# A change to a kernel

A Trainium2 kernel in raw Bass. Each change is traced through the code before it is run; then its result is given, and at the end why.

## The inputs

From the reference program:

~~~python
kernel_name = 'mk_perceiver_d2_seqx_r8_098fa1'
~~~

The reference program's inputs, by name, type and shape:

~~~text
x: float32 [2, 32, 512]
ctx_4096: float32 [2, 512, 512]
L0_xattn_Wq: float32 [512, 4096]
L0_xattn_bq: float32 [4096]
L0_xattn_Wkv: float32 [512, 2048]
L0_xattn_bkv: float32 [2048]
L0_xattn_Wo: float32 [4096, 512]
L0_xattn_bo: float32 [512]
L0_attn_w_gate: float32 [1376, 512]
L0_attn_w_up: float32 [1376, 512]
L0_attn_w_down: float32 [512, 1376]
L0_ffn_w12: float32 [1024, 512]
L0_ffn_b12: float32 [1024]
L0_ffn_w3: float32 [512, 512]
L0_ffn_b3: float32 [512]
L1_xattn_Wq: float32 [512, 4096]
L1_xattn_Wk: float32 [512, 1024]
L1_xattn_Wv: float32 [512, 1024]
L1_xattn_Wo: float32 [4096, 512]
L1_xattn_q_norm_w: float32 [128]
L1_xattn_k_norm_w: float32 [128]
L1_attn_Wq: float32 [512, 512]
L1_attn_Wk: float32 [512, 128]
L1_attn_Wv: float32 [512, 128]
L1_attn_Wo: float32 [512, 512]
L1_ffn_W: float32 [512, 512]
L1_ffn_b: float32 [512]
~~~

## The kernel

This version passes the check below. Parts that the changes do not touch are left out, as marked.

~~~python
from contextlib import ExitStack
import numpy as np
import concourse.bass as bass
from concourse import mybir
F32 = mybir.dt.float32
F32R = mybir.dt.float32r
BF16 = mybir.dt.bfloat16
U32 = mybir.dt.uint32
ALU = mybir.AluOpType
ACT = mybir.ActivationFunctionType
AX = mybir.AxisListType.X
P = 128
B, L, D = 2, 32, 512
T = B * L
S = 512
KT = D // P
NH, NKV, HD = 32, 8, 128
G = NH // NKV
NP = NKV // 2
I1 = 1376
IT = -(-I1 // P)
KDROP = I1 // 2
HALF = I1 // 2
CW = HALF // 2
M2 = 512
AH, AKV, AD = 32, 8, 16
SCALE = 1.0 / float(np.sqrt(HD))
LN_EPS, RMS_EPS, BIT_EPS = 1e-5, 1e-6, 1e-5
# ... lines 29 to 34 stand in the diff
    def put(name, a):
        a = np.asarray(a)
        a = a if a.dtype == np.uint32 else np.ascontiguousarray(a, np.float32).view(np.uint32)
        full = np.zeros((P, a.shape[1]), np.uint32)
        full[:a.shape[0]] = a
        at[name] = (sum(c.shape[1] for c in cols), a.shape[1])
        cols.append(full)
    put("ident", np.eye(P))
# ... lines 43 to 47 left out
    ang = (np.arange(L, dtype=np.float32)[:, None] * inv[None, :]).astype(np.float32)
    put("cos", np.tile(np.cos(ang), (P // L, 1)))
    put("sin", np.tile(np.sin(ang), (P // L, 1)))
    q, k = np.arange(P)[:, None] % T, np.arange(T)[None, :]
    put("mask", np.where((q // L == k // L) & (q % L >= k % L), 0.0, NEG))
    put("block", np.kron(np.eye(8), np.ones((AD, 1))))
    return np.concatenate(cols, 1), at
def bank_plan():
    order = [("ctx", t) for t in range(8)] + [("rows",), ("x", 0)]
    order += [("Q", 0, 0), ("QT", 0, 0)]
    order += [("K", 0, 0, i) for i in range(4)] + [("V", 0, 0, i) for i in range(4)]
    gaps = (2, 2, 2, 1, 1)
    def attention(layer, p, fill, spread=gaps):
        out, n = [], 0
        for k in spread:
            out.append(fill[n:n + k])
            n += k
        out.append(fill[n:])
        return out
    loops = {}
    for p in range(NP):
        if p < NP - 1:
            fill = [("Q", 0, p + 1)] + [("K", 0, p + 1, i) for i in range(4)] + [("QT", 0, p + 1)]
            fill += [("V", 0, p + 1, i) for i in range(4)]
            loops[0, p] = attention(0, p, fill)
        else:
            fill = [("wg", t) for t in range(IT)] + [("wu", t) for t in range(IT)]
            loops[0, p] = attention(0, p, fill, (4, 4, 4, 3, 3))
        order += sum(loops[0, p], [])
    def context1(p):
        k, v, kt = [[(n, 1, p, i) for i in range(4)] for n in ("K", "V", "KT")]
# ... lines 79 to 98 stand in the diff
              L0_xattn_bo, L0_attn_w_gate, L0_attn_w_up, L0_attn_w_down, L0_ffn_w12, L0_ffn_b12, L0_ffn_w3,
              L0_ffn_b3, L1_xattn_Wq, L1_xattn_Wk, L1_xattn_Wv, L1_xattn_Wo, L1_xattn_q_norm_w,
              L1_xattn_k_norm_w, L1_attn_Wq, L1_attn_Wk, L1_attn_Wv, L1_attn_Wo, L1_ffn_W, L1_ffn_b, out):
    order, loops, search = bank_plan()
    use = {name: i for i, name in enumerate(order)}
    WQ, WO = (L0_xattn_Wq, L1_xattn_Wq), (L0_xattn_Wo, L1_xattn_Wo)
    with ExitStack() as stack:
        def sb(name, shape, dt=F32):
            return stack.enter_context(nc.sbuf_tensor(name, shape, dt))
        def ps(name, shape=(P, 512)):
# ... lines 109 to 118 stand in the diff
        def const(name, rows=P):
            o, n = at[name]
            return csts[0:rows, o:o + n]
        ident, ones = const("ident"), const("ones").broadcast_to([P, P])
        ctx_hi, ctx_lo = sb("ctx_hi", [P, KT, B * S], F32R), sb("ctx_lo", [P, KT, B * S], F32R)
        wk_in, wv_in = sb("wk_in", [P, KT, 2 * HD]), sb("wv_in", [P, KT, 2 * HD])
        wk_hi, wk_lo = sb("wk_hi", [P, KT, 2 * HD], F32R), sb("wk_lo", [P, KT, 2 * HD], F32R)
        wv_hi, wv_lo = sb("wv_hi", [P, KT, 2 * HD], F32R), sb("wv_lo", [P, KT, 2 * HD], F32R)
        wq_sb = sb("wq_sb", [P, KT, 8 * HD])
        wo_sb = sb("wo_sb", [P, 8, D])
        KLEN = S + L
        PAIR = 4 * KLEN + 8 * 2 * HD
        kv = sb("kv", [P, 3 * PAIR])
        late = sb("late", [P, IT * D + 4 * D])
        stage = sb("stage", [P, STG, D])
        work = sb("work", [P, 5184])
        rows = sb("rows", [P, P])
# ... lines 136 to 138 left out
        brow = sb("brow", [5, D])
        xres, xn = sb("xres", [T, D]), sb("xn", [T, D])
# ... lines 141 to 144 left out
        def kT_of(slot):
            return kv[:, base[slot]:base[slot] + 4 * KLEN].rearrange("p (j b k) -> p j b k", j=2, b=B)
        def v_of(slot):
            o = base[slot] + 4 * KLEN
            return kv[:, o:o + 8 * 2 * HD].rearrange("p (t n) -> p t n", t=8)
        gT = kv[:, PAIR:PAIR + KT * I1].rearrange("p (k i) -> p k i", k=KT)
        uT = late[:, 0:KT * I1].rearrange("p (k i) -> p k i", k=KT)
# ... lines 152 to 154 left out
        ctx_in = wo_sb
        aWq = late[:, 0:KT * D].rearrange("p (k n) -> p k n", k=KT)
        aWkv = late[:, KT * D:KT * D + KT * 256].rearrange("p (k n) -> p k n", k=KT)
        aWo = late[:, 3072:3072 + KT * D].rearrange("p (k n) -> p k n", k=KT)
        bW = late[:, 5120:5120 + KT * D].rearrange("p (k n) -> p k n", k=KT)
        Pr = work[:, 0:2 * KLEN].rearrange("p (r k) -> p r k", r=2)
        PT = work[:, 1088:1088 + 2 * 512].rearrange("p (r k g) -> p r k g", r=2, k=4)
        PTl = work[:, 2112:2112 + 256].rearrange("p (r g) -> p r g", r=2)
# ... lines 163 to 165 left out
        lat = work[:, 3904:3904 + 256]
        gs, up, mag = [work[0:T, i * I1:(i + 1) * I1] for i in range(3)]
        junk = work[0:T, 3 * I1:3 * I1 + HALF].bitcast(BF16)
        sT = knat[:, :, :].rearrange("p a b -> p (a b)")[:, 0:IT * T].rearrange("p (t n) -> p t n", t=IT)
# ... lines 170 to 184 left out
        bxT = free["bxT"].bitcast(BF16).rearrange("p (k n) -> p k n", k=KT)
        lsc = rows
        norms = [n for n in order if n[:2] in (("K", 1), ("Q", 1), ("LN", 1))]
        vl = work[0:L, 4160:5184].rearrange("p (r b n) -> p r b n", r=2, b=B)
        def bias_seed(pe, dst, r, **kw):
# ... lines 190 to 203 stand in the diff
        lo_done, rstd_done, krstd_done, pool_chain = [
            sem(n) for n in ("lo_done", "rstd_done", "krstd_done", "pool_chain")]
        negmax_done, probs_done, o_copied, x_done, xn_done, stat_done, dve_chain, w_read, exp_sum_read = [
            sem(n) for n in ("negmax_done", "probs_done", "o_copied", "x_done", "xn_done", "stat_done",
                             "dve_chain", "w_read", "exp_sum_read")]
        s_done, h_done, gu_read = sem("s_done"), sem("h_done"), sem("gu_read")
        rope_done, causal_max_done, causal_exp_done, causal_probs_done = [
# ... lines 211 to 232 stand in the diff
        @block.sync
        def _(sp):
            def load_kv(n):
                layer, p = n
                i = load_at[n]
                if i:
                    prev = kv_loads[i - 1]
                    if prev[0] == "lat":
                        full(sp, ("LN", 1, prev[1]))
                    else:
                        sp.wait_ge(lo_done, 2 * (splits.index(prev) + 1))
                        sp.wait_ge(hi_done, 2 * (splits.index(prev) + 1))
                c = slice(2 * HD * p, 2 * HD * (p + 1))
                if layer == 0:
                    wk, wv = L0_xattn_Wkv[:, c], L0_xattn_Wkv[:, NKV * HD + 2 * HD * p:NKV * HD + 2 * HD * (p + 1)]
                else:
                    wk, wv = L1_xattn_Wk[:, c], L1_xattn_Wv[:, c]
                sp.dma_start(wk_in[:, :, :], wk.rearrange("(k p) n -> p k n", p=P)).then_inc(d_wk, 16)
                sp.dma_start(wv_in[:, :, :], wv.rearrange("(k p) n -> p k n", p=P)).then_inc(d_wv, 16)
            def load_wq(layer, p):
                if (layer, p) != (0, 0):
                    full(sp, ("Q", layer, p - 1) if p else ("Q", 0, NP - 1))
                sp.dma_start(wq_sb[:, :, :], WQ[layer][:, 8 * HD * p:8 * HD * (p + 1)]
                             .rearrange("(k p) n -> p k n", p=P)).then_inc(d_wq, 16)
            def load_wo(layer, p):
                if (layer, p) == (0, 0):
                    full(sp, ("ctx", 7))
                elif p == 0:
                    sp.wait_ge(h_done, 1)
                else:
                    sp.wait_ge(w_done, layer * (NP + 2) + p)
                sp.dma_start(wo_sb[:, :, :], WO[layer][8 * HD * p:8 * HD * (p + 1), :]
                             .rearrange("(h p) n -> p h n", p=P)).then_inc(d_wo, 16)
            def load_stage(n):
                i = staged[n]
                kind, t = n
                if i >= STG:
                    full(sp, stage_order[i - STG])
                dst = stage[:, i % STG, :]
                if kind == "wd":
                    r = tile_rows(t)
                    dst = dst.rearrange("p (a n) -> p a n", a=4)[:, :, 0:r]
                    src = L0_attn_w_down[:, t * P:t * P + r].rearrange("(a p) n -> p a n", p=P)
                else:
                    w = {"wg": L0_attn_w_gate, "wu": L0_attn_w_up, "w12": L0_ffn_w12, "w3": L0_ffn_w3}[kind]
# ... lines 278 to 311 stand in the diff
                load_stage(n)
            load_kv((1, 2))
# ... lines 314 to 328 stand in the diff
        @block.tensor
        def _(pe):
            turn = [0]
            def take(name):
# ... lines 333 to 346 stand in the diff
                mm.then_inc(a_full, 1)
            def turn_x(n, src=None):
                a = take(n)
                src = xn if src is None else src
                for k in range(KT):
                    mm = pe.transpose(a[:, k * T:(k + 1) * T], src[0:T, k * P:(k + 1) * P], ident[0:T, 0:T])
                mm.then_inc(a_full, 1)
# ... lines 354 to 356 left out
            def queries(layer, p):
                pe.wait_ge(d_wq, 16 * (layer * NP + p + 1))
                if p == 0:
                    emptied(pe, ("x", 3 * layer))
                a = take(("Q", layer, p))
# ... lines 362 to 365 left out
                mm.then_inc(a_full, 1)
            def turn_queries(layer, p):
                emptied(pe, ("Q", layer, p))
                a = take(("QT", layer, p))
                for g in range(G):
                    mm = pe.transpose(a[:, g * P:(g + 1) * P], qnat[:, g * P:(g + 1) * P], ident)
                mm.then_inc(a_full, 1)
# ... lines 373 to 376 left out
            def thrice(dst, st, mv):
                for k in range(KT):
                    for n, (a, b) in enumerate(((0, 0), (0, 1), (1, 0))):
# ... lines 380 to 384 left out
            def keys0(p, i):
# ... lines 386 to 392 left out
                thrice(a[:, :], lambda n, k: (wk_hi, wk_lo)[n][:, k, j * HD:(j + 1) * HD],
                       lambda n, k: ctx_of(n, k, slice(b * S, (b + 1) * S))).then_inc(a_full, 1)
            def by_token(name, w, part):
# ... lines 396 to 402 left out
                mm.then_inc(a_full, 1)
            def turn_keys1(p, i):
# ... lines 405 to 408 left out
                mm.then_inc(a_full, 1)
            def latents(p):
# ... lines 411 to 418 left out
                mm.then_inc(a_full, 1)
            def turn_latents(p):
# ... lines 421 to 424 left out
                mm.then_inc(a_full, 1)
            def latent_scores(p):
# ... lines 427 to 432 left out
                mm.then_inc(a_full, 1)
            def ternary(r):
# ... lines 435 to 438 left out
                mm.then_inc(a_full, 1)
            def bit_scale():
                pe.wait_ge(b_w, 1)
                a = take(("bB",))
                pe.matmul(a[:, 0:1], ones, sm(60), start=True, stop=True).then_inc(a_full, 1)
            def weight_tile(name):
                kind, t = name
                i = staged[name]
                pe.wait_ge(d_st[i % STG], 16 * (i // STG + 1))
                r = P if kind in ("w12", "w3") else tile_rows(t)
# ... lines 449 to 455 left out
                mm.then_inc(a_full, 1)
            def general(name):
# ... lines 458 to 472 left out
                elif kind == "LT":
# ... lines 474 to 476 left out
                elif kind == "bW":
                    ternary(name[1])
                elif kind == "bB":
                    bit_scale()
                elif kind == "bb":
                    bias_seed(pe, take(name)[0:T, :], 4, start=True, stop=True).then_inc(a_full, 1)
                else:
                    weight_tile(name)
            def scores(layer, p, u):
                j, b = u // 2, u % 2
                n = unit(layer, p, u)
                slot = p % (3 if layer else 2)
                if u == 0:
                    emptied(pe, ("QT", layer, p))
                    if layer == 0:
                        emptied(pe, ("K", 0, p, 2))
                        emptied(pe, ("K", 0, p, 3))
# ... lines 494 to 499 left out
                mm = pe.matmul(bankS[:, n % 2, :], q, kT_of(slot)[:, j, b, 0:S], start=True, stop=True)
                mm.then_inc(scores_done, 1)
            def turn_probs(layer, p, u):
                n = unit(layer, p, u)
                pe.wait_ge(probs_done, n + 1)
# ... lines 505 to 514 stand in the diff
                slot = p % (3 if layer else 2)
                if u == 0:
                    emptied(pe, ("V", layer, p, 2))
                    emptied(pe, ("V", layer, p, 3))
                pe.wait_ge(pt_copied, n + 1)
                if n:
                    pe.wait_ge(o_copied, n)
                o = bankO[:, 0:P]
                c = slice(j * HD, (j + 1) * HD)
                for k in range(4):
# ... lines 525 to 551 stand in the diff
                f(1)
                outputs(layer, p, 0)
                turn_probs(layer, p, 1)
                scores(layer, p, 3)
                f(2)
                outputs(layer, p, 1)
                turn_probs(layer, p, 2)
                f(3)
# ... lines 560 to 568 stand in the diff
            a = take(("rows",))
            pe.transpose(a[:, 0:50], rows[0:50, :], ident[0:50, 0:50]).then_inc(a_full, 1)
            turn_norm(0)
            queries(0, 0)
            turn_queries(0, 0)
            for i in range(4):
                keys0(0, i)
            for i in range(4):
                by_token(("V", 0, 0, i), (wv_hi, wv_lo), 1)
            for p in range(NP):
                cross(0, p)
            turn_norm(1)
# ... lines 581 to 587 stand in the diff
                    for k in range(KT):
                        for h in range(2):
                            o = h * HALF + c * CW
                            mm = pe.matmul(dst[h * T:(h + 1) * T, c, 0:CW], xT[:, k, :], w[:, k, o:o + CW],
                                           start=(k == 0), stop=(k == KT - 1))
                mm.then_inc(s, 1)
            for name in search:
                general(name)
            pe.wait_ge(s_done, 1)
            for n, ts in enumerate((range(8), range(8, IT))):
                a = take(("sT", n))
                for t in ts:
                    r = tile_rows(t)
                    mm = pe.transpose(a[0:r, (t % 8) * T:(t % 8 + 1) * T], gs[:, t * P:t * P + r], ident[0:T, 0:T])
                mm.then_inc(a_full, 1)
            emptied(pe, ("sT", 0))
            emptied(pe, ("sT", 1))
            emptied(pe, ("wd", IT - 2))
            emptied(pe, ("wd", IT - 1))
            pe.wait_ge(w_read, 1)
            for t in range(IT):
                r, half = tile_rows(t), t % 2
                mm = pe.matmul(bankW[half * T:(half + 1) * T, :], sT[0:r, t, :], dT[0:r, t, :],
                               start=(t < 2), stop=(t >= IT - 2))
            mm.then_inc(w_done, 1)
            turn_norm(2)
            emptied(pe, ("x", 2))
            emptied(pe, ("w12", 7))
            emptied(pe, ("w12", 6))
            for h in range(2):
                bias_seed(pe, bankS[h * T:(h + 1) * T, 0, :], 1 + h, start=True, stop=False)
# ... lines 619 to 634 left out
            mm.then_inc(w_done, 1)
# ... lines 636 to 650 left out
            mm.then_inc(a_full, 1)
# ... lines 652 to 655 left out
            mm.then_inc(a_full, 1)
# ... lines 657 to 660 left out
            mm.then_inc(a_full, 1)
# ... lines 662 to 669 left out
            for n in range(2):
# ... lines 671 to 673 left out
                mm.then_inc(a_full, 1)
# ... lines 675 to 684 left out
            pe.wait_ge(o_copied, 8 * NP + 1)
# ... lines 686 to 692 left out
            mm.then_inc(w_done, 1)
# ... lines 694 to 701 left out
            mm.then_inc(a_full, 1)
        @block.scalar
        def _(act):
            def copy(name, dst, src, **kw):
                full(act, name)
                act.activation(dst, src, ACT.Copy).then_inc(empties(name), 1)
            def split_hi(layer, p):
                n = splits.index((layer, p))
                for part, (kind, src, dst, d) in enumerate((("K", wk_in, wk_hi, d_wk), ("V", wv_in, wv_hi, d_wv))):
                    act.wait_ge(d, 16 * (load_at[layer, p] + 1))
# ... lines 712 to 714 left out
                    act.activation(dst[:, :, :], src[:, :, :], ACT.Copy).then_inc(hi_done, 1)
            def squares(name, rows, heads):
# ... lines 717 to 720 left out
                dst = {"K": knat[:, name[-1] % 2, :], "Q": qnat, "LN": lat}[name[0]]
# ... lines 722 to 727 left out
            def general(name):
# ... lines 729 to 742 left out
                elif kind == "K":
                    _, _, p, i = name
                    m = norms.index(name)
                    squares(name, P, 4)
                    act.wait_ge(krstd_done, m + 1)
                    for h in range(4):
                        c = slice(h * HD, (h + 1) * HD)
                        q = act.activation(knat[:, i % 2, c], a[:, c], ACT.Copy, scale=sm(80 + 4 * (m % 4) + h))
                    q.then_inc(empties(name), 1)
                elif kind == "V" and name[1] == 1:
                    _, _, p, i = name
                    copy(name, v_of(p % 3)[:, 2 * i:2 * i + 2, :], a[:, :].rearrange("p (t n) -> p t n", t=2))
                elif kind == "KT":
                    _, _, p, i = name
                    b, o = i // 2, (i % 2) * 256
                    dst = kT_of(p % 3)[:, :, b, o:o + 256].rearrange("p j (t k) -> p t j k", t=2)
                    copy(name, dst, a[:, :].rearrange("p (t j k) -> p t j k", t=2, j=2))
                elif kind in ("Q", "LN"):
                    squares(name, P if kind == "Q" else T, 4 if kind == "Q" else 2)
                elif kind in ("wg", "wu") and name[1] % 2 == 0:
                    r = tile_rows(name[1])
                    dst = (gT if kind == "wg" else uT)[:, :, name[1] * P:name[1] * P + r]
                    copy(name, dst, a[:, :].rearrange("p (k n) -> p k n", k=KT)[:, :, 0:r])
                elif kind == "wd":
                    r = tile_rows(name[1])
                    copy(name, dT[0:r, name[1], :], a[0:r, :])
                elif kind in ("w12", "w3"):
                    dst = (w12T if kind == "w12" else w3T)[:, :, name[1] * P:(name[1] + 1) * P]
                    copy(name, dst, a[:, :].rearrange("p (k n) -> p k n", k=KT))
            def exps(layer, p, u):
                n = unit(layer, p, u)
# ... lines 774 to 779 stand in the diff
                    e = act.activation(Pr[:, r, S:KLEN], lsc[:, u * L:(u + 1) * L], ACT.Exp,
                                       bias=sm(8 * r), accum_out=sm(8 * r + 2))
                e.then_inc(exp_done, 1)
            def copy_turned(layer, p, u):
                n = unit(layer, p, u)
                act.wait_ge(pt_done, n + 1)
# ... lines 786 to 795 stand in the diff
                exps(layer, p, 0)
                exps(layer, p, 1)
                f(0)
                copy_turned(layer, p, 0)
                exps(layer, p, 2)
                f(1)
                copy_turned(layer, p, 1)
                exps(layer, p, 3)
                f(2)
                copy_turned(layer, p, 2)
                f(3)
# ... lines 807 to 812 stand in the diff
                               .rearrange("p (k n) -> p k n", k=KT), ACT.Copy).then_inc(ctx_hi_done, 1)
            split_hi(0, 0)
            general(("Q", 0, 0))
            for i in range(4):
                general(("K", 0, 0, i))
            for p in range(NP):
                split_hi(*splits[p + 1])
                cross(0, p)
            act.wait_ge(gate_done, 1)
            for h in range(2):
                act.activation(gs[:, h * HALF:(h + 1) * HALF].rearrange("p (c n) -> p c n", c=2),
                               bankS[h * T:(h + 1) * T, :, 0:CW], ACT.Silu).then_inc(silu_done, 1)
            for name in search:
                general(name)
                if name in (("V", 1, 0, 3), ("V", 1, 1, 3)):
                    split_hi(1, name[2] + 1)
            act.wait_ge(h_done, 1)
            act.activation(qnat[0:T, :], bankS[0:T, 0, :], ACT.Silu).then_inc(silu_done, 1)
# ... lines 831 to 837 stand in the diff
            act.activation(aP[:, :], aP[:, :], ACT.Exp, scale=float(AD) ** -0.5).then_inc(causal_exp_done, 1)
            act.wait_ge(b_g, 1)
            act.activation(by[0:T, :], by[0:T, :], ACT.Gelu).then_inc(b_g, 1)
        @block.gpsimd
        def _(pool):
            chain = [0]
# ... lines 844 to 847 left out
            def inverse_root(dst, src, scale, eps, done):
                n = src.shape[0]
                w = src.shape[1]
                link(pool.tensor_scalar(dst, src, scale, eps, ALU.mult, ALU.add))
                pool.tensor_tensor(dst, dst, sm(48, w, n), ALU.pow).then_inc(done, 1)
# ... lines 853 to 855 left out
            def split_lo(layer, p):
                n = splits.index((layer, p))
                for part, (src, hi, lo, d) in enumerate(((wk_in, wk_hi, wk_lo, d_wk), (wv_in, wv_hi, wv_lo, d_wv))):
                    pool.wait_ge(hi_done, 2 * n + part + 1)
                    pool.tensor_tensor(lo[:, :, :], src[:, :, :], hi[:, :, :].bitcast(F32), ALU.subtract)\
                        .then_inc(lo_done, 1)
            def norm(name):
                m = norms.index(name)
                pool.wait_ge(ss_done, m + 1)
                if m >= 4:
                    emptied(pool, norms[m - 4])
                rows, heads = (T, 2) if name[0] == "LN" else (P, 4)
                inverse_root(sm(80 + 4 * (m % 4), heads, rows), sm(64 + 4 * (m % 4), heads, rows), 1.0 / HD,
# ... lines 869 to 873 left out
            layer_norm(1)
            for name in search:
                if name in norms:
                    norm(name)
                if name in (("V", 1, 0, 3), ("V", 1, 1, 3)):
# ... lines 879 to 886 stand in the diff
            layer_norm(5)
            pool.wait_ge(b_x, 1)
            inverse_root(sm(36, 1, T), sm(35, 1, T), 1.0 / D, BIT_EPS, b_x)
        @block.vector
        def _(dve):
# ... lines 892 to 896 left out
            def copy(name, dst, src):
                full(dve, name)
                dve.tensor_copy(dst, src).then_inc(empties(name), 1)
            def stats():
                link(dve.bn_stats(sm(20, 6, T), xres[:, :]))
                dve.bn_aggr(sm(32, 2, T), sm(20, 6, T)).then_inc(stat_done, 1)
            def normalise(layer):
                dve.wait_ge(rstd_done, layer + 1)
                dve.tensor_scalar(xn[:, :], xres[:, :], sm(32, 1, T), sm(34, 1, T), ALU.subtract, ALU.mult)\
                   .then_inc(xn_done, 1)
            def turned_x(layer):
                copy(("x", layer), xT[:, :, :], bank(("x", layer))[:, 0:KT * T].rearrange("p (k n) -> p k n", k=KT))
            def add_halves(n):
                dve.wait_ge(w_done, (4, 5, 6, 10, 11)[n])
                link(dve.tensor_tensor(xres[:, :], xres[:, :], bankW[0:T, :], ALU.add))
                dve.tensor_tensor(xres[:, :], xres[:, :], bankW[T:P, :], ALU.add).then_inc(w_read, 1)
                dve.wait_ge(w_read, n + 1)
            def general(name):
                kind = name[0]
                a = bank(name)
                if kind == "Q" and name[1] == 1:
# ... lines 918 to 946 left out
                elif kind == "QT":
                    layer, p = name[1:]
                    full(dve, name)
                    for j in range(2):
                        src = a[:, :].rearrange("p (g j b l) -> p j g b l", g=G, j=2, b=B)[:, j]
                        dst = qT[:, 2 * j:2 * j + 2, :].rearrange("p b (g l) -> p g b l", g=G)
# ... lines 953 to 967 left out
                elif kind in ("wg", "wu") and name[1] % 2:
                    r = tile_rows(name[1])
                    dst = (gT if kind == "wg" else uT)[:, :, name[1] * P:name[1] * P + r]
                    copy(name, dst, a[:, :].rearrange("p (k n) -> p k n", k=KT)[:, :, 0:r])
                elif kind == "bB":
# ... lines 973 to 977 left out
                    dve.tensor_scalar(bW[:, :, :], bW[:, :, :], -1.0, None, ALU.max).then_inc(b_w, 1)
# ... lines 979 to 987 left out
            def negmax(layer, p, u):
# ... lines 989 to 993 left out
                if not layer:
                    dve.tensor_reduce(sm(8 * r), bankS[:, r, :], AX, ALU.max, negate=True).then_inc(negmax_done, 1)
# ... lines 996 to 999 left out
            def probs(layer, p, u):
# ... lines 1001 to 1007 left out
                dve.tensor_scalar(Pr[:, r, 0:w], Pr[:, r, 0:w], sm(8 * r + 3), None, ALU.mult).then_inc(probs_done, 1)
            def outputs(layer, p, u):
# ... lines 1010 to 1012 left out
                if u == 0 and n:
                    dve.wait_ge(w_done, p + 6 * layer)
                dst = oT[:, G * j:G * (j + 1), b * L:(b + 1) * L]
                src = bankO[:, 0:P].rearrange("p (g l) -> p g l", g=G)
# ... lines 1017 to 1021 left out
                o.then_inc(o_copied, 1)
            def cross(layer, p):
                gap = loops[layer, p]
# ... lines 1025 to 1043 left out
            dve.wait_ge(d_x, 16)
            stats()
            for t in range(8):
                name = ("ctx", t)
                dve.wait_ge(ctx_hi_done, t + 1)
                full(dve, name)
                c = slice(t * P, (t + 1) * P)
                dve.tensor_tensor(ctx_lo[:, :, c], bank(name)[:, :].rearrange("p (k n) -> p k n", k=KT),
                                  ctx_hi[:, :, c].bitcast(F32), ALU.subtract).then_inc(empties(name), 1)
            normalise(0)
            copy(("rows",), colw[:, 0:50], bank(("rows",))[:, 0:50])
            emptied(dve, ("rows",))
            link(dve.tensor_scalar(bqs[:, :], colw[:, 0:NH], SCALE, None, ALU.mult))
            link(dve.scalar_tensor_tensor(out=qkw[:, :], in0=colw[:, 48:49], scalar=SCALE, in1=colw[:, 49:50],
                                          op0=ALU.mult, op1=ALU.mult))
            turned_x(0)
            general(("QT", 0, 0))
            for i in range(4):
                general(("V", 0, 0, i))
            for p in range(NP):
# ... lines 1064 to 1066 left out
            normalise(1)
            turned_x(1)
            dve.wait_ge(silu_done, 2)
            link(dve.scalar_tensor_tensor(out=mag, in0=gs, scalar=-1.0, in1=gs, op0=ALU.mult, op1=ALU.max))
            dve.wait_ge(up_done, 1)
            for h in range(2):
# ... lines 1073 to 1079 stand in the diff
            for i in range(NBIT):
                link(dve.tensor_scalar(junk, mag, cand, 0.0, ALU.is_lt, ALU.add, accum_out=cnt))
                link(dve.tensor_scalar(flip.bitcast(U32), cnt, float(KDROP), bit[:, i:i + 1], ALU.is_ge, ALU.mult))
                link(dve.scalar_tensor_tensor(out=cand.bitcast(U32), in0=flip.bitcast(U32),
                                              scalar=nxt[:, i:i + 1].bitcast(U32), in1=cand.bitcast(U32),
                                              op0=ALU.bitwise_or, op1=ALU.bitwise_xor))
            link(dve.tensor_scalar(junk, mag, cand, 0.0, ALU.is_lt, ALU.add, accum_out=cnt))
            link(dve.tensor_scalar(tie, cnt, -1.0, float(KDROP), ALU.mult, ALU.add))
# ... lines 1088 to 1090 left out
            link(dve.tensor_tensor(mag, mag, gs, ALU.mult))
            link(dve.scalar_tensor_tensor(out=mag, in0=mag, scalar=tie, in1=junk, op0=ALU.is_gt, op1=ALU.max))
            dve.tensor_tensor(gs, mag, up, ALU.mult).then_inc(s_done, 1)
            for n, (a, b) in enumerate(((0, 8), (8, IT))):
                src = bank(("sT", n))[:, 0:(b - a) * T].rearrange("p (t n) -> p t n", n=T)
                full(dve, ("sT", n))
                if n == 0:
                    dve.tensor_copy(sT[:, 0:8, :], src).then_inc(empties(("sT", 0)), 1)
                else:
                    r = tile_rows(IT - 1)
                    link(dve.tensor_copy(sT[:, 8:IT - 1, :], src[:, 0:IT - 9, :]))
                    dve.tensor_copy(sT[0:r, IT - 1, :], src[0:r, IT - 9, :]).then_inc(empties(("sT", 1)), 1)
# ... lines 1103 to 1107 left out
            dve.tensor_tensor(qnat[0:T, :], qnat[0:T, :], bankS[T:P, 0, :], ALU.mult).then_inc(s_done, 1)
            copy(("hT",), xT[:, :, :], bank(("hT",))[:, 0:KT * T].rearrange("p (k n) -> p k n", k=KT))
# ... lines 1110 to 1124 left out
            src = bank(("x", 4))[:, 0:KT * T].rearrange("p (k n) -> p k n", k=KT)
            link(dve.tensor_copy(xTT[:, :, 0:T], src))
            dve.tensor_copy(xTT[:, :, T:P], src).then_inc(empties(("x", 4)), 1)
# ... lines 1128 to 1130 left out
            heads = a[:, 0:384].rearrange("p (h s d) -> p h s d", s=2, d=AD // 2)
# ... lines 1132 to 1139 left out
            for h in range(2):
                r = slice(h * T, (h + 1) * T)
                src = aqk[r, 256 + h * 64:256 + (h + 1) * 64].rearrange("p (k d) -> p k d", d=AD)
# ... lines 1143 to 1152 left out
            for j in range(2):
                for h in range(2):
                    src = bank(("aKT",))[:, j * P + h * T:j * P + (h + 1) * T]
# ... lines 1156 to 1161 left out
            dve.wait_ge(scores_done, 8 * NP + 1)
# ... lines 1163 to 1171 left out
            dve.tensor_tensor(pr, pr, wide(sm(144, 16)), ALU.mult).then_inc(causal_probs_done, 1)
            for n in range(2):
                copy(("aP", n), aPT[:, 4 * n:4 * n + 4, :], bank(("aP", n))[:, :].rearrange("p (m t) -> p m t", m=4))
            dve.wait_ge(o_done, 8 * NP + 1)
            dve.tensor_copy(qnat[0:T, :], bankO[0:T, :]).then_inc(o_copied, 1)
# ... lines 1177 to 1196 left out
            dve.scalar_tensor_tensor(out=by[0:T, :], in0=bank(("bX",))[0:T, :], scalar=sm(42, 1, T),
                                     in1=b_bias[0:T, :], op0=ALU.mult, op1=ALU.add).then_inc(b_g, 1)
            link(dve.tensor_tensor(xn[:, :], xn[:, :], xres[:, :], ALU.add))
            dve.wait_ge(b_g, 2)
            dve.tensor_tensor(xres[:, :], xn[:, :], by[0:T, :], ALU.add).then_inc(x_done, 1)
# ... lines 1202 to 1205 left out
def kernel(**inputs):
# ... lines 1207 to 1211 left out
    cst = nc.dram_tensor("shape_constants", table.shape, U32, kind="ExternalInput").ap()
# ... lines 1213 to 1220 left out
~~~

## The check

Each version is built for the chip and then run in the instruction-level simulator with its race detector on. The run must end, and the outputs must be finite and agree with the reference within bounds. A version can fail by a data race, a semaphore race, a deadlock, NaN or inf, wrong values, a read of memory that it has not written, or a refusal by the build. The simulator fills memory that was never written with NaN and refuses most reads of bytes that still belong to an earlier tile. The race detector takes semaphore waits and drains, with what follows from them, as order. Queue order serves between TensorE's matmuls and transposes, except in the row-tile case below; on another engine it does not order a compute instruction's write after an earlier compute instruction's read, whatever the distance. It also counts as data races, when nothing orders them, two engines on one PSUM bank and 32-partition quadrant, reads included; two matmuls from different row tiles of one tiling mode into one bank and quadrant; and two Pool instructions in which different Q7 cores both read or both write the same 16 partitions, the cores being counted from each operand's start partition. A wait on an engine's compute instruction covers its earlier compute instructions. Most reads of SBUF or PSUM bytes last written under another tensor's name are refused, padding included.

## Change 1, to the kernel above

~~~diff
--- before.py
+++ after.py
@@ -29,6 +29,7 @@
 NEG = -1e30
 ROUND = 12582912.0
 NBIT = 31
+NA = 3
 STG = 3
 def shape_constants():
     cols, at = [], {}
@@ -79,20 +80,24 @@
         return [k[0], v[0], k[1], v[1], kt[0], k[2], v[2], kt[1], k[3], v[3], kt[2], kt[3]]
     order += [("x", 1)]
     search = context1(0) + [("wd", t) for t in range(IT)] + context1(1)
-    search += [("w12", t) for t in range(8)] + [("w3", t) for t in range(4)] + context1(2)
+    search += [("w12", t) for t in range(8)] + [("w3", t) for t in range(4)]
     order += search
     order += [("sT", 0), ("sT", 1), ("x", 2), ("hT",), ("x", 3)]
     order += [("Q", 1, 0), ("LN", 1, 0), ("QT", 1, 0), ("LT", 1, 0), ("LS", 1, 0)]
-    extra = {0: [("bB",), ("bb",)], 1: [("bW", r) for r in range(KT)], 2: context1(3), 3: []}
+    c3 = context1(3)
+    extra = {0: [("bB",)] + context1(2) + [("bb",)], 1: [("bW", r) for r in range(KT)] + c3[:5], 2: c3[5:], 3: []}
     for p in range(NP):
         fill = extra[p]
         if p < NP - 1:
-            n = 4 if len(extra[p]) > 4 else 1
-            fill = [("Q", 1, p + 1), ("LN", 1, p + 1)] + fill[:n] + [("QT", 1, p + 1), ("LT", 1, p + 1)] + fill[n:]
+            n = 5
+            fill = fill[:2] + [("Q", 1, p + 1), ("LN", 1, p + 1)] + fill[2:n] + [("QT", 1, p + 1), ("LT", 1, p + 1)] \
+                + fill[n:]
             fill += [("LS", 1, p + 1)]
-        spread = (3, 3, 3, 2, 2) if len(fill) > 10 else (2, 1, 2, 1, 1)
-        loops[1, p] = attention(1, p, fill, spread)
-        order += sum(loops[1, p], [])
+        spread = (3, 3, 3, 2, 2) if p == 0 else (3, 3, 2, 2, 1)
+        gap = loops[1, p] = attention(1, p, fill, spread)
+        for u in range(4):
+            order += gap[u] + [("LP", p, u)]
+        order += gap[4] + gap[5]
     order += [("x", 4), ("aQ",), ("aQT",), ("aKT",), ("aP", 0), ("aP", 1), ("aOT",), ("x", 5), ("bX",)]
     return order, loops, search
 def perceiver(nc, cst, at, x, ctx_4096, L0_xattn_Wq, L0_xattn_bq, L0_xattn_Wkv, L0_xattn_bkv, L0_xattn_Wo,
@@ -109,10 +114,10 @@
             return stack.enter_context(nc.psum_tensor(name, list(shape), F32))
         def sem(name):
             return stack.enter_context(nc.semaphore(name))
-        bankA = [ps("bankA0"), ps("bankA1")]
+        bankA = [ps(f"bankA{i}") for i in range(NA)]
         bankS = ps("bankS", (P, 2, 512))
-        bankT = ps("bankT", (P, 2, 512))
-        bankO = ps("bankO")
+        bankTO = ps("bankTO", (P, 2, 512))
+        bankT, bankO = bankTO[:, 0, :], bankTO[:, 1, :]
         bankW = ps("bankW")
         ncst = cst.shape[1]
         csts = sb("csts", [P, ncst])
@@ -190,14 +195,14 @@
             return pe.matmul(dst, ident[0:5, r:r + 1].broadcast_to([5, T]), brow[:, :], **kw)
         def sm(o, n=1, rows=P):
             return small[0:rows, o:o + n]
-        d_cst, d_ctx, d_x, d_rows = sem("d_cst"), sem("d_ctx"), sem("d_x"), sem("d_rows")
+        d_cst, d_x, d_rows = sem("d_cst"), sem("d_x"), sem("d_rows")
+        d_ctx = [sem(f"d_ctx{i}") for i in range(4)]
         d_wk, d_wv, d_wq, d_wo, d_late, d_out = [sem(n) for n in ("d_wk", "d_wv", "d_wq", "d_wo", "d_late", "d_out")]
         d_st = [sem(f"d_st{i}") for i in range(STG)]
-        d_half, d_half2 = sem("d_half"), sem("d_half2")
         a_full = sem("a_full")
         scores_done, pt_done, o_done, w_done = [sem(n) for n in ("scores_done", "pt_done", "o_done", "w_done")]
         gate_done, up_done = sem("gate_done"), sem("up_done")
-        a_free = [sem("a_free0"), sem("a_free1")]
+        a_free = [sem(f"a_free{i}") for i in range(NA)]
         hi_done, exp_done, pt_copied, silu_done, ss_done = [
             sem(n) for n in ("hi_done", "exp_done", "pt_copied", "silu_done", "ss_done")]
         ctx_hi_done, act_chain = sem("ctx_hi_done"), sem("act_chain")
@@ -211,22 +216,22 @@
             sem(n) for n in ("rope_done", "causal_max_done", "causal_exp_done", "causal_probs_done")]
         b_w, b_x, b_g = [sem(n) for n in ("b_w", "b_x", "b_g")]
         def bank(name):
-            return bankA[use[name] % 2]
+            return bankA[use[name] % NA]
         def full(eng, name):
             eng.wait_ge(a_full, use[name] + 1)
         def emptied(eng, name):
             i = use[name]
-            eng.wait_ge(a_free[i % 2], i // 2 + 1)
+            eng.wait_ge(a_free[i % NA], i // NA + 1)
         def empties(name):
-            return a_free[use[name] % 2]
+            return a_free[use[name] % NA]
         stage_order = [n for n in order if n[0] in ("wg", "wu", "wd", "w12", "w3")]
         staged = {n: i for i, n in enumerate(stage_order)}
         def tile_rows(t):
             return min(P, I1 - t * P)
         splits = [(0, p) for p in range(NP)] + [(1, p) for p in range(NP)]
-        kv_loads = [(0, p) for p in range(NP)] + [(1, p) for p in range(3)] + [("lat", p) for p in range(NP)]
+        kv_loads = [(0, p) for p in range(NP)] + [(1, 0), (1, 1), (1, 2), ("lat", 0), ("lat", 1), (1, 3),
+                                                  ("lat", 2), ("lat", 3)]
         load_at = {n: i for i, n in enumerate(kv_loads)}
-        load_at[1, 3] = load_at["lat", 3]
         def unit(layer, p, u):
             return (layer * NP + p) * 4 + u
         block = stack.enter_context(nc.Block())
@@ -278,34 +283,26 @@
                     r = tile_rows(t) if kind in ("wg", "wu") else P
                     dst, src = dst[0:r, :], w[t * P:t * P + r, :]
                 sp.dma_start(dst, src).then_inc(d_st[i % STG], 16)
-            sp.dma_start(xres[:, :], x.rearrange("b l d -> (b l) d")).then_inc(d_x, 16)
-            sp.dma_start(csts[:, :].bitcast(U32), cst).then_inc(d_cst, 16)
-            for h, s in ((0, d_ctx), (1, d_half)):
-                sp.dma_start(ctx_in[:, 4 * h:4 * h + 4, :], ctx_4096[h].rearrange("(t p) d -> p t d", p=P))\
-                  .then_inc(s, 16)
+            for h, d in enumerate(d_ctx):
+                sp.dma_start(ctx_in[:, 2 * h:2 * h + 2, :], ctx_4096[h // 2, (h % 2) * 256:(h % 2 + 1) * 256, :]
+                             .rearrange("(t p) d -> p t d", p=P)).then_inc(d, 16)
             load_wq(0, 0)
             load_kv((0, 0))
-            r = 0
-            for a, n in ((L0_xattn_bq, 32), (L0_xattn_bkv, 16), (L1_xattn_q_norm_w, 1), (L1_xattn_k_norm_w, 1)):
-                sp.dma_start(rows[r:r + n, :], a.rearrange("(h d) -> h d", d=HD)).then_inc(d_rows, 16)
-                r += n
-            r = 0
-            for a in (L0_xattn_bo, L0_ffn_b12, L0_ffn_b3, L1_ffn_b):
-                n = a.shape[0] // D
-                sp.dma_start(brow[r:r + n, :], a.rearrange("(a n) -> a n", a=n)).then_inc(d_rows, 16)
-                r += n
             load_wo(0, 0)
-            for p in range(1, NP):
-                load_kv((0, p))
-                load_wq(0, p)
-                load_wo(0, p)
+            load_kv((0, 1))
+            load_wq(0, 1)
+            load_kv((0, 2))
+            load_wq(0, 2)
+            load_wo(0, 1)
+            load_kv((0, 3))
+            load_wq(0, 3)
             for n in stage_order[:STG]:
                 load_stage(n)
+            load_wo(0, 2)
             load_kv((1, 0))
             load_wq(1, 0)
-            for n in stage_order[STG:2 * IT]:
-                load_stage(n)
-            for n in stage_order[2 * IT:2 * IT + STG]:
+            load_wo(0, 3)
+            for n in stage_order[STG:2 * IT + STG]:
                 load_stage(n)
             load_kv((1, 1))
             for n in stage_order[2 * IT + STG:3 * IT + STG]:
@@ -314,15 +311,21 @@
             for n in stage_order[3 * IT + STG:]:
                 load_stage(n)
             load_kv(("lat", 0))
+            load_wo(1, 0)
             sp.wait_ge(w_done, NP + 2)
-            load_wo(1, 0)
-            for dst, src in ((aWq, L1_attn_Wq), (aWkv[:, :, 0:128], L1_attn_Wk), (aWkv[:, :, 128:256], L1_attn_Wv),
-                             (aWo, L1_attn_Wo), (bW, L1_ffn_W)):
+            for dst, src in ((bW, L1_ffn_W), (aWq, L1_attn_Wq), (aWkv[:, :, 0:128], L1_attn_Wk),
+                             (aWkv[:, :, 128:256], L1_attn_Wv), (aWo, L1_attn_Wo)):
                 sp.dma_start(dst, src.rearrange("(k p) n -> p k n", p=P)).then_inc(d_late, 16)
-            for p in range(1, NP):
-                load_wq(1, p)
-                load_kv(("lat", p))
-                load_wo(1, p)
+            load_wq(1, 1)
+            load_kv(("lat", 1))
+            load_wq(1, 2)
+            load_kv((1, 3))
+            load_wo(1, 1)
+            load_kv(("lat", 2))
+            load_wq(1, 3)
+            load_kv(("lat", 3))
+            load_wo(1, 2)
+            load_wo(1, 3)
             sp.wait_ge(x_done, 1)
             sp.dma_start(out.rearrange("b l d -> (b l) d"), xres[:, :]).then_inc(d_out, 16)
             sp.wait_ge(d_out, 16)
@@ -333,14 +336,14 @@
                 assert order[turn[0]] == name, (order[turn[0]], name)
                 i = turn[0]
                 turn[0] += 1
-                if i >= 2:
-                    pe.wait_ge(a_free[i % 2], i // 2)
-                return bankA[i % 2]
+                if i >= NA:
+                    pe.wait_ge(a_free[i % NA], i // NA)
+                return bankA[i % NA]
             def ctx_tile(t):
                 if t == 0:
                     pe.wait_ge(d_cst, 16)
-                if t % 4 == 0:
-                    pe.wait_ge((d_ctx, d_half)[t // 4], 16)
+                if t % 2 == 0:
+                    pe.wait_ge(d_ctx[t // 2], 16)
                 a = take(("ctx", t))
                 for k in range(KT):
                     mm = pe.transpose(a[:, k * P:(k + 1) * P], ctx_in[:, t, k * P:(k + 1) * P], ident)
@@ -505,10 +508,11 @@
                 if n:
                     pe.wait_ge(pt_copied, n)
                 for k in range(4):
-                    mm = pe.transpose(bankT[:, 0, k * P:(k + 1) * P], Pr[:, n % 2, k * P:(k + 1) * P], ident)
+                    mm = pe.transpose(bankT[:, k * P:(k + 1) * P], Pr[:, n % 2, k * P:(k + 1) * P], ident)
+                mm.then_inc(pt_done, 1)
                 if layer:
-                    mm = pe.transpose(bankT[0:L, 1, 0:P], Pr[:, n % 2, S:KLEN], ident)
-                mm.then_inc(pt_done, 1)
+                    a = take(("LP", p, u))
+                    pe.transpose(a[0:L, 0:P], Pr[:, n % 2, S:KLEN], ident).then_inc(a_full, 1)
             def outputs(layer, p, u):
                 j, b = u // 2, u % 2
                 n = unit(layer, p, u)
@@ -525,27 +529,31 @@
                     mm = pe.matmul(o, v_of(slot)[:, 4 * b + k, c], PT[:, n % 2, k, :], start=(k == 0),
                                    stop=(k == 3 and not layer))
                 if layer:
+                    emptied(pe, ("LP", p, u))
                     mm = pe.matmul(o, vl[:, p % 2, b, c], PTl[0:L, n % 2, :], start=False, stop=True)
                 mm.then_inc(o_done, 1)
-            def wo_sum(layer, p):
-                pe.wait_ge(o_copied, unit(layer, p, 3) + 1)
+            def wo_sum(layer, p, heads):
+                pe.wait_ge(o_copied, unit(layer, p, 1 if heads[-1] < G else 3) + 1)
                 pe.wait_ge(d_wo, 16 * (layer * NP + p + 1))
                 if p == 0 and layer:
                     pe.wait_ge(w_read, 3)
-                for h in range(8):
+                for h in heads:
                     half = h % 2
                     first = p == 0 and h < 2
                     last = p == NP - 1 and h >= 6 and not (half == 0 and not layer)
                     mm = pe.matmul(bankW[half * T:(half + 1) * T, :], oT[:, h, :], wo_sb[:, h, :],
                                    start=first, stop=last)
-                if p == NP - 1 and not layer:
-                    mm = bias_seed(pe, bankW[0:T, :], 0, start=False, stop=True)
-                mm.then_inc(w_done, 1)
+                if heads[-1] == 7:
+                    if p == NP - 1 and not layer:
+                        mm = bias_seed(pe, bankW[0:T, :], 0, start=False, stop=True)
+                    mm.then_inc(w_done, 1)
             def cross(layer, p):
                 gap = loops[layer, p]
                 f = lambda n: [general(x) for x in gap[n]]
                 scores(layer, p, 0)
                 scores(layer, p, 1)
+                if p:
+                    wo_sum(layer, p - 1, range(8))
                 f(0)
                 turn_probs(layer, p, 0)
                 scores(layer, p, 2)
@@ -560,9 +568,12 @@
                 outputs(layer, p, 2)
                 turn_probs(layer, p, 3)
                 f(4)
+                if p == NP - 1:
+                    wo_sum(layer, p, range(4))
                 outputs(layer, p, 3)
                 f(5)
-                wo_sum(layer, p)
+                if p == NP - 1:
+                    wo_sum(layer, p, range(4, 8))
             for t in range(8):
                 ctx_tile(t)
             pe.wait_ge(d_rows, 128)
@@ -581,7 +592,7 @@
             emptied(pe, ("x", 1))
             pe.wait_ge(exp_done, 4 * NP)
             pe.wait_ge(pt_copied, 4 * NP)
-            for w, dst, s, names in ((gT, bankS, gate_done, "wg"), (uT, bankT, up_done, "wu")):
+            for w, dst, s, names in ((gT, bankS, gate_done, "wg"), (uT, bankTO, up_done, "wu")):
                 emptied(pe, (names, IT - 2))
                 emptied(pe, (names, IT - 1))
                 for c in range(2):
@@ -774,6 +785,8 @@
                 act.wait_ge(negmax_done, n + 1)
                 if n >= 2:
                     act.wait_ge(pt_done, n - 1)
+                if n >= 4 * NP + 2:
+                    full(act, ("LP", (n - 2) // 4 - NP, (n - 2) % 4))
                 r = n % 2
                 e = act.activation(Pr[:, r, 0:S], bankS[:, r, :], ACT.Exp, bias=sm(8 * r), accum_out=sm(8 * r + 1))
                 if layer:
@@ -786,10 +799,10 @@
                 if n >= 2:
                     act.wait_ge(o_done, n - 1)
                 r = n % 2
-                c = act.activation(PT[:, r, :, :], bankT[:, 0, :].rearrange("p (k g) -> p k g", k=4), ACT.Copy)
+                act.activation(PT[:, r, :, :], bankT.rearrange("p (k g) -> p k g", k=4), ACT.Copy)\
+                   .then_inc(pt_copied, 1)
                 if layer:
-                    c = act.activation(PTl[0:L, r, :], bankT[0:L, 1, 0:P], ACT.Copy)
-                c.then_inc(pt_copied, 1)
+                    copy(("LP", p, u), PTl[0:L, r, :], bank(("LP", p, u))[0:L, 0:P])
             def cross(layer, p):
                 gap = loops[layer, p]
                 f = lambda n: [general(x) for x in gap[n]]
@@ -807,6 +820,17 @@
                 copy_turned(layer, p, 3)
                 f(4)
                 f(5)
+            act.dma_start(csts[:, :].bitcast(U32), cst).then_inc(d_cst, 16)
+            act.dma_start(xres[:, :], x.rearrange("b l d -> (b l) d")).then_inc(d_x, 16)
+            r = 0
+            for a, n in ((L0_xattn_bq, 32), (L0_xattn_bkv, 16), (L1_xattn_q_norm_w, 1), (L1_xattn_k_norm_w, 1)):
+                act.dma_start(rows[r:r + n, :], a.rearrange("(h d) -> h d", d=HD)).then_inc(d_rows, 16)
+                r += n
+            r = 0
+            for a in (L0_xattn_bo, L0_ffn_b12, L0_ffn_b3, L1_ffn_b):
+                n = a.shape[0] // D
+                act.dma_start(brow[r:r + n, :], a.rearrange("(a n) -> a n", a=n)).then_inc(d_rows, 16)
+                r += n
             for t in range(8):
                 full(act, ("ctx", t))
                 act.activation(ctx_hi[:, :, t * P:(t + 1) * P], bank(("ctx", t))[:, :]
@@ -831,7 +855,7 @@
             for name in (("Q", 1, 0), ("LN", 1, 0)):
                 general(name)
             for p in range(NP):
-                if p == 2:
+                if p == 1:
                     split_hi(1, 3)
                 cross(1, p)
             act.wait_ge(causal_max_done, 1)
@@ -879,8 +903,8 @@
                     split_lo(1, name[2] + 1)
             layer_norm(2)
             layer_norm(3)
-            for name in norms[12:]:
-                if name == ("K", 1, 3, 0):
+            for name in norms[8:]:
+                if name == ("Q", 1, 2):
                     split_lo(1, 3)
                 norm(name)
             layer_norm(4)
@@ -1073,7 +1097,7 @@
                 c = slice(h * HALF, (h + 1) * HALF)
                 link(dve.tensor_tensor(up[:, c].rearrange("p (c n) -> p c n", c=2),
                                        gs[:, c].rearrange("p (c n) -> p c n", c=2),
-                                       bankT[h * T:(h + 1) * T, :, 0:CW], ALU.mult))
+                                       bankTO[h * T:(h + 1) * T, :, 0:CW], ALU.mult))
             cand, cnt, flip, tie = sm(100, 1, T), sm(101, 1, T), sm(102, 1, T), sm(103, 1, T)
             bit, nxt = const("bit", T), const("next", T)
             link(dve.memset(cand, 2.0))
~~~

### Trace

1. Hunks in order.
- `NA = 3`: third `bankA`.
- `bank_plan`: `context1(2)` leaves `search`, `context1(3)` is split, new spreads, and `("LP", p, u)` entries.
- PSUM: `bankTO` holds `bankT` and `bankO`.
- Semaphores: four `d_ctx`; `d_half` and `d_half2` go; three `a_free`.
- Helpers: modulo `NA`; `kv_loads` gains `(1, 3)` between lat 1 and lat 2.
- SP: reordered loads; cst, x, rows and biases move to ACT.
- PE: `take`, `ctx_tile`, LP in `turn_probs`, `emptied` in `outputs`, split and delayed `wo_sum`, up into `bankTO`.
- ACT: LP wait in `exps`, split copies, `split_hi(1, 3)` at p = 1.
- Pool: `norms[8:]`. DVE: reads `bankTO`.

2. PSUM space: 3 + 2 (`bankS`) + 2 (`bankTO`) + 1 (`bankW`) = 8 banks, exactly full. `bankT` and `bankO` are different banks of one tensor, so ACT reading `bankT` beside a PE write of `bankO` shares no bank.

3. Order against `take`. PE runs f(0), LP0, scores 2, f(1), LP1, f(2), LP2, f(3), LP3, f(4), f(5). The plan adds `gap[u] + [("LP", p, u)]` for u = 0..3, then gaps 4 and 5. These agree.
- p = 0 has 19 fills: [bB,K20,Q11][LN11,V20,K21][V21,QT11,LT11][KT20,K22][V22,KT21][K23,V23,KT22,KT23,bb,LS11].
- p = 1 has 14: [bW0,bW1,Q12][LN12,bW2,bW3][K30,QT12][LT12,V30][K31][V31,KT30,LS12].
- p = 2 has 12: [K32,V32,Q13][LN13,KT31,K33][V33,QT13][LT13,KT32][KT33][LS13].
- p = 3 has none.

4. Ring counts. Use i waits for `a_free[i % 3] >= i // 3`, and its emptying makes the value i // 3 + 1. The next increment on that bank needs the PE to have seen this one, so no threshold has two sources.

5. Do paired waits that once covered both banks still cover everything with three? `emptied(pe, ("V", layer, p, 2))` and index 3 leave tiles 0 and 1 to engine order. Layer 0's V tiles are emptied by DVE, layer 1's by ACT, and K(0) by ACT alone; a wait on a later instruction of that engine covers them. For `wg` and `wu`, t = 9 is DVE and t = 10 is ACT, so each engine's last copy is named. All `wd` and all `w12` tiles are on ACT.

6. LP data. `pt_done` now fires before the LP transpose reads `Pr[:, n % 2, S:KLEN]`. Can `exps` overwrite it? At n = 18, `full(act, ("LP", 0, 0))` closes the u = 0 read; n = 20 waits LP(0,2), n = 31 LP(3,1). n = 16 and 17 follow layer 0, which has no LP.
`PTl` is written after `o_done >= n - 1`, which covers output n - 2, and is read after `emptied(pe, ("LP", p, u))`. The transpose gives 32 rows by 128 columns from `ident`, inside one bank, and ACT may read PSUM.

7. LP and deadlock. Place bB at 0: LP0 is 3, LN11 4, V20 5, K21 6, LP1 7. LP0 needs bB emptied by DVE, V20 needs Q11, K21 needs LP0 copied by ACT, and LP1 needs LN11. ACT reaches `copy_turned` 0 before `exps` 2, and the PE raises `pt_done` before it takes LP. LP2 (11) needs V21 in ACT's f(2), which precedes `copy_turned` 2. LP3 (14) needs LP2. In p = 3, LP3 needs only LP0. DVE's `cross` order is left out, so its f(1) cannot be checked against a dependency on LP1; no printed line makes such a cycle.

8. Delayed `wo_sum`. In `cross(0, 1)` it follows scores 0 and 1, waits `o_copied >= 4` and `d_wo >= 16`, then makes `w_done` 1. DVE's `outputs` with u = 0 waits `w_done, p + 6 * layer` before rewriting `oT`, so heads 0 to 7 are safe. In the last p, heads 0..3 wait for unit 1's copy, which completes j = 0, while DVE then writes only heads 4..7. `w_done` ends layer 0 at 4 and layer 1 at 10, which `add_halves` expects. Starts occur at p = 0 on h = 0 and 1, after `w_read >= 3` in layer 1.

9. SP order. `load_wo(0, 1)` needs `w_done >= 1`, from `cross(0, 1)`; kv(0,1) and wq(0,1) were issued before it. wq(0,3) needs Q(0,2), whose weights precede it too. `load_wo(0, 3)` needs `wo_sum(0, 2)`, before f(0) of p = 3, so stages from 3 on are not needed first. In layer 1, `load_wo(1, 1)` needs `w_done >= 7`, made before f(0) of p = 1; lat 2 follows it and LN12 is in gap 1. `load_wo(1, 2)` waits 8 after lat 3, which LN13 needs.

10. `kv_loads`: lat 0 is 7, lat 1 is 8, (1,3) is 9, lat 2 is 10. Load (1,3) waits for LN11; lat 2 waits `lo_done` and `hi_done >= 16`. ACT's split 7 precedes `cross(1, 1)`, after K23 and V23 in p = 0. Pool's precedes the norm of Q12, the first norm of p = 1. K30 comes in gap 2, after both. `latents` and the hi-buffer guard are left out.

11. Norms: search has 8, so `norms[8:]` starts with Q10. ACT's K20 is m = 10, K23 is m = 15; the latter needs Q11 (m = 11) emptied, earlier on DVE. ACT waits for `krstd_done` at m = 15 and 20, so the slots of 16, 17 and 21 to 23 have been consumed.

12. Aliases. V30 goes to slot 0 after the PE finished p = 0. QT is in gap 2 each time, after scores 3, so `qT` is not overwritten early. LN12 rewrites `vl[:, 0]` after output(0,3). `load_wo(1, 0)` now waits only for `h_done`, not `w_done >= 6`. Is `w3T` in `wo_sb`? Its definition is left out; `w12T` needs 4096 words, exactly `wo_sb`, and `late` has 5632 + 2048, exactly `dT` and `w3T`. The sizes support the guard. The late loads still wait for 6.

13. Up writes `bankO`'s bank. The PE has already waited `o_copied >= 16` in `wo_sum(0, 3, range(4, 8))`. Layer 1 writes it after `s_done`, which follows DVE's read of `bankTO`.

14. Initial loads. Quarter h fills tiles 2h and 2h + 1 from batch h // 2, and `t % 2 == 0` waits on its own semaphore. Eight row and bias DMAs total 128, matching `d_rows, 128`. `d_late` is reordered but still totals 80; its consumers are left out, and only a full-count wait would suit five DMAs in flight, as the Trainium skill's DMA page explains for shared semaphores.

15. Weighing: no printed line leads to a failure. The riskiest new access is the LP read of `Pr` after `pt_done`, closed by `full(act, ("LP", (n - 2) // 4 - NP, (n - 2) % 4))`. The remaining doubt is the unseen DVE loop and the early `wo_sb` load. The forecast is a pass.

Verdict before the run: it passes the check (chance of passing: 77 in 100).

### Result

The version passed the check.

## Why change 1 passed

A near version deadlocked:

~~~text
DeadlockException: Deadlock detected!
simulate(): machine quiescent with 5 timeline(s) still parked — deadlock:
  Core 0: DVE waits for PL, PL waits for ACT, ACT waits for DVE.
  Core 0: DVE is stuck at I-4619 (EventSemaphore, just before kernel.py:948): krstd_done (Sem135) is 8 and must be >= 9. PL I-4019 (TensorTensor, kernel.py:876) would add 1, but comes 2 instructions after I-4016, where PL is stuck; 11 more instructions would add to it.
[cut]
~~~

From that version to this one:

~~~diff
--- before.py
+++ after.py
@@ -904,6 +904,6 @@
             layer_norm(2)
             layer_norm(3)
-            for name in norms[12:]:
-                if name == ("K", 1, 3, 0):
+            for name in norms[8:]:
+                if name == ("Q", 1, 2):
                     split_lo(1, 3)
                 norm(name)
~~~

The easiest place to break was the Pool norm sequence. `search` loses `context1(2)`, so the search loop now runs only the K norms of p = 0 and 1: 8 entries of `norms`. `for name in norms[8:]:` continues at Q(1,0), m = 8, and runs all 16 remaining norms.

The near version kept `norms[12:]`. Nobody normalised m = 8 to 11: Q(1,0), LN(1,0), K(1,2,0), Q(1,1). The message fits exactly: `krstd_done (Sem135) is 8 and must be >= 9`, with DVE waiting for m = 8. Pool had gone on to m = 12, LN(1,1). Likely it waited for `ss_done` 13, which follows ACT's squares; the message prints only that Pool waits for ACT and ACT for DVE.

The other edited line guards a second cycle. `kv_loads` puts `(1, 3)` before `("lat", 2)`, whose load waits `lo_done` 16. LN(1,2), m = 17, precedes K(1,3,0), m = 18. A split left at `("K", 1, 3, 0)` would therefore come after the norm of latents that likely need that load (the body of `latents` is left out; not run alone). `if name == ("Q", 1, 2):` puts it at m = 16, matching ACT's `if p == 1:`. The rule comes from the code: each norm is one increment, awaited by index.

The trace in hindsight. The forecast was right. Step 11 decided it: search holds 8 norms, so `norms[8:]` begins at Q(1,0); step 10 placed the Pool split before Q(1,2) and counted `lo_done` 16. Recounted, the indices 10, 11, 15 and 16, the gap lists of 19, 14 and 12, and the `w_done` values hold. 

Step 15 ranked the LP read of `Pr` as riskiest; the near run instead points at the norms. Step 7's DVE order, step 10's `latents` and hi-buffer guard, step 12's placement of `w3T` and `dT`, and step 14's `d_late` consumers rested on left-out lines. The pass settles those doubts for the checker's run; it does not settle them for the chip.

To carry over. When tiles move out of one engine's loop into a later phase, recount the start index of the loop that resumes the shared list, and check that any buffer split inside it comes before the first item whose load waits for that split.
